# A change to a kernel

A Trainium2 kernel in Tile for eight cores. Each change is traced through the code before it is run; then its result is given, and at the end why.

## The inputs

From the reference program:

~~~python
kernel_name = 'mk_macaron_d1_jaxref_r4_5c4b86'
~~~

The reference program's inputs, by name, type and shape, before any split over the cores:

~~~text
L0_attn_x: bfloat16 [2, 2048, 256]
L0_attn_W_dq: bfloat16 [256, 64]
L0_attn_W_uq: bfloat16 [64, 256]
L0_attn_W_dkv: bfloat16 [256, 64]
L0_attn_W_uk: bfloat16 [64, 256]
L0_attn_W_uv: bfloat16 [64, 256]
L0_attn_W_o: bfloat16 [256, 256]
L0_ffn_wqkv: bfloat16 [2, 256, 1536]
L0_ffn_q_scale: bfloat16 [2, 64]
L0_ffn_k_scale: bfloat16 [2, 64]
L0_ffn_wo: bfloat16 [2, 512, 256]
L0_ffn_ln_g: bfloat16 [2, 256]
L0_ffn_ln_b: bfloat16 [2, 256]
L0_ffn_w1: bfloat16 [2, 256, 1364]
L0_ffn_b1: bfloat16 [2, 1364]
L0_ffn_w2: bfloat16 [2, 682, 256]
L0_ffn_b2: bfloat16 [2, 256]
~~~

## The kernel

This version passes the check below. Parts that the changes do not touch are left out, as marked.

~~~python
import ml_dtypes
import numpy as np
import concourse.bass as bass
from concourse import mybir
A = mybir.ActivationFunctionType
O = mybir.AluOpType
X = mybir.AxisListType.X
F16 = mybir.dt.float16
F32 = mybir.dt.float32
BF = mybir.dt.bfloat16
GROUP = [list(range(8))]
T = 512
HALO = 128
# ... lines 14 to 22 left out
def _tables():
# ... lines 24 to 26 left out
    pos = np.arange(-HALO, T, dtype=np.float64)
    ang = pos[None] * inv[:, None]
    sc = base[:, None] ** ((pos[None] - 192) / 64)
    cq, sq = 8.0 * np.cos(ang) * sc, 8.0 * np.sin(ang) * sc
    ck, sk = np.cos(ang) / sc, np.sin(ang) / sc
    rep = lambda t: np.tile(t, (4, 1))
    rope = np.stack([rep(cq), rep(sq), rep(ck), rep(sk)], 1).astype(np.float32)
    eye = np.eye(128)
    kk, qq = np.arange(128)[:, None], np.arange(128)[None]
    tri = np.where(kk <= qq, 0.0, NEG)
# ... lines 37 to 39 left out
    mats = np.concatenate([m.astype(np.float64) for m in (eye, eye - 1 / 256, -np.ones((128, 128)) / 256, np.ones((128, 128)) / 256, blk, -eye / MSC, tri.T, tri, kbias)], 1)
    return rope.astype(np.float16), mats.astype(ml_dtypes.bfloat16)
class Net:
    def __init__(self, tc, ins, outs, P, PS):
        self.tc, self.nc, self.ins, self.outs, self.P, self.PS = tc, tc.nc, ins, outs, P, PS
    def big(self, dt=F32, shape=None):
        return self.PS.tile(shape or [128, 2, 512], dt, name="big", tag="big", bufs=self.nbig)
    def one(self, dt=F32, shape=None):
        return self.PS.tile(shape or [128, 512], dt, name="one", tag="one", bufs=self.none)
    def tmp(self, shape, dt, tag, bufs=2):
        return self.P.tile(shape, dt, name=tag, tag=tag, bufs=bufs)
    def keep(self, shape, dt, name):
        return self.P.tile(shape, dt, name=name, tag=name, bufs=1)
    def after(self, inst, prev, why):
        self.tc.add_manual_dep(inst.ins, prev.ins.name, mybir.DependencyInfo(mybir.DependencyClass.NoSync, mybir.DependencyReason.DATA), reason=why)
    def setup(self):
        nc, ins, keep = self.nc, self.ins, self.keep
        rope, mats = _tables()
        nc.scalar.preload_act_table_set("natural_log_exp_and_others")
        xin = keep([128, 4, 256], BF, "xin")
        nc.sync.dma_start(out=xin[:], in_=ins["L0_attn_x"].rearrange("a (t p) d -> p (a t) d", p=128))
        self.xin = xin
        matb = keep([128, 1025], BF, "matb")
# ... lines 63 to 65 left out
        self.eyeb, self.cen, self.mcen, self.var1, self.blk, self.meye = [mat(i) for i in range(6)]
        self.triq, self.trik = mat(6), mat(7)
        self.tri2 = matb[:, None, 768:1024].rearrange("p a (b c) -> p a b c", b=2).to_broadcast([128, 2, 2, 128])
        self.raw, self.wqkv, self.wqk = [], [], []
        wsrc = [ins["L0_ffn_wqkv"][l].rearrange("(k p) f -> p k f", p=128) for l in range(2)]
        self.raw = [self.tmp([128, 2, 1024], BF, "raw", 2) for l in range(2)]
        self.wqkv = [keep([128, 2, 512], BF, f"wv{l}") for l in range(2)]
        nc.sync.dma_start(out=self.raw[0][:], in_=wsrc[0][:, :, 0:1024])
        rows = keep([48, 128], BF, "rows")
        nc.gpsimd.memset(rows[:], 0.0)
        for n, r in (("L0_ffn_q_scale", 0), ("L0_ffn_k_scale", 4)):
            nc.gpsimd.dma_start(out=rows[r:r + 4, :].rearrange("r (j d) -> r j d", j=4), in_=ins[n].rearrange("l (h d) -> (l h) d", h=2)[:, None, :].to_broadcast([4, 4, 32]))
        for n, r in (("L0_ffn_ln_g", 8), ("L0_ffn_ln_b", 12), ("L0_ffn_b2", 16)):
            nc.gpsimd.dma_start(out=rows[r:r + 4, :], in_=ins[n].rearrange("l (k p) -> (l k) p", p=128))
        b1d = ins["L0_ffn_b1"]
        for l in range(2):
            for g in range(2):
                nc.gpsimd.dma_start(out=rows[20 + 11 * l + 5 * g:25 + 11 * l + 5 * g, :], in_=b1d[l, 682 * g:682 * g + 640].rearrange("(c p) -> c p", p=128))
            nc.gpsimd.dma_start(out=rows[30 + 11 * l:31 + 11 * l, :].rearrange("r (g f) -> r g f", g=2)[:, :, 0:42], in_=b1d[l:l + 1, :].rearrange("l (g f) -> l g f", g=2)[:, :, 640:682])
        ropef = keep([128, 4, HALO + T], F16, "ropef")
        rope_d = nc.inline_tensor(rope)
        nc.scalar.dma_start(out=ropef[:], in_=rope_d[:, :, :])
        self.ropef = ropef
        cst = keep([128, 4], F32, "cst")
        flag_d = nc.inline_tensor(np.tile(np.array([0, 1, 1, 1, 0, 1, 1, 1], np.float32)[:, None], (1, 128)))
        pid = nc.scalar.partition_id()
        nc.scalar.dma_start(out=cst[:, 3:4], in_=flag_d[bass.ds(pid, 1), :].rearrange("a p -> p a"))
        nc.vector.memset(cst[:, 1:2], 1e-5)
        nc.vector.memset(cst[:, 2:3], 1e-30)
        self.kbias, self.eps, self.tiny, self.flag = cst[:, 0:1], cst[:, 1:2], cst[:, 2:3], cst[:, 3:4]
        nc.scalar.dma_start(out=self.wqkv[0][:], in_=wsrc[0][:, :, 1024:1536])
# ... lines 97 to 103 stand in the diff
        eye16 = keep([128, 128], F16, "eye16")
        nc.vector.tensor_copy(eye16[:], self.eyeb)
        self.eye16 = eye16[:]
        nc.vector.tensor_copy(cst[:, 0:1], matb[:, 1024:1025])
        self.x16 = keep([128, 2, 1 + HALO + T], F16, "x16")
# ... lines 109 to 116 stand in the diff
        self.hT = keep([128, 6, T], F16, "hT")
        nc.gpsimd.memset(self.hT[:, 5, :], 0.0)
        self.load_x()
        self.cols = keep([128, 48], F32, "cols")
        self.colb = keep([128, 48], BF, "colb")
        tp = self.one(BF, [128, 48])
        nc.tensor.transpose(tp[:], rows[:], self.eyeb[0:48, 0:48])
        nc.vector.tensor_copy(self.cols[:], tp[:])
        nc.vector.tensor_copy(self.colb[:], tp[:])
        self.b2 = lambda l, k: self.cols[:, 16 + 2 * l + k:17 + 2 * l + k]
        self.prep_qk(0)
    def prep_qk(self, l):
        nc, keep = self.nc, self.keep
        wp = keep([128, 2, 2, 2, 2, 128], BF, f"wqk{l}")
# ... lines 131 to 145 stand in the diff
        eng.dma_start(out=self.w1b[l][:], in_=ins["L0_ffn_w1"][l].rearrange("(k p) f -> p k f", p=128))
        eng.dma_start(out=self.wo[l][:], in_=ins["L0_ffn_wo"][l].rearrange("(k p) f -> p k f", p=128))
        nc.gpsimd.memset(self.w2[l][:, 5, :], 0.0)
        eng.dma_start(out=self.w2[l][:, 0:5, :], in_=ins["L0_ffn_w2"][l, 0:640].rearrange("(k p) f -> p k f", p=128))
        eng.dma_start(out=self.w2[l][0:42, 5, :], in_=ins["L0_ffn_w2"][l, 640:682])
    def prep_ff(self, l):
        nc, keep, w1b = self.nc, self.keep, self.w1b[l]
        w1 = keep([128, 2, 11, 128], F16, f"w1s{l}")
        w1p = keep([128, 2, 128], BF, f"w1p{l}")
        nc.gpsimd.memset(w1p[:], 0.0)
        for g in range(2):
            nc.gpsimd.tensor_copy(w1p[:, :, 64 * g:64 * g + 42], w1b[:, :, 682 * g + 640:682 * g + 682])
        for k in range(2):
            lg = self.cols[:, 8 + 2 * l + k:9 + 2 * l + k]
            nc.vector.tensor_scalar(w1[:, k, 0:10, :].rearrange("p (g c) f -> p g (c f)", g=2), w1b[:, k, :].rearrange("p (g f) -> p g f", g=2)[:, :, 0:640], lg, None, op0=O.mult)
            nc.vector.tensor_scalar(w1[:, k, 10, :], w1p[:, k, :], lg, None, op0=O.mult)
        pb = self.one()
        for c in range(11):
            for k in range(2):
                if c < 10:
                    o = 128 * c if c < 5 else 682 + 128 * (c - 5)
                    lh = w1b[:, k, o:o + 128]
                else:
                    lh = w1p[:, k, :]
                nc.tensor.matmul(pb[:, c:c + 1], lh, self.colb[:, 12 + 2 * l + k:13 + 2 * l + k], start=(k == 0), stop=(k == 1))
        b1 = keep([128, 11], F32, f"b1{l}")
        nc.vector.tensor_tensor(b1[:], pb[:, 0:11], self.cols[:, 20 + 11 * l:31 + 11 * l], op=O.add)
        self.w1[l], self.b1[l] = w1, b1
    def load_mla(self):
        nc, ins, keep = self.nc, self.ins, self.keep
        wd = keep([128, 2, 128], BF, "wd")
        nc.sync.dma_start(out=wd[:, :, 0:64], in_=ins["L0_attn_W_dq"].rearrange("(k p) f -> p k f", p=128))
        nc.sync.dma_start(out=wd[:, :, 64:128], in_=ins["L0_attn_W_dkv"].rearrange("(k p) f -> p k f", p=128))
        wu = keep([128, 2, 64], BF, "wu")
        wuv = keep([128, 2, 32], BF, "wuv")
        nc.gpsimd.memset(wu[:], 0.0)
        nc.gpsimd.memset(wuv[:], 0.0)
        for h in range(2):
            nc.sync.dma_start(out=wu[0:64, h, 32 * h:32 * h + 16], in_=ins["L0_attn_W_uq"][:, 16 * h:16 * h + 16])
        nc.sync.dma_start(out=wu[64:128, 0, :].rearrange("p (h d) -> p h d", h=2)[:, :, 0:16], in_=ins["L0_attn_W_uk"].rearrange("p (h d) -> p h d", h=2))
        nc.sync.dma_start(out=wuv[64:128, :, 0:16], in_=ins["L0_attn_W_uv"].rearrange("p (h d) -> p h d", h=2))
        nc.gpsimd.tensor_scalar(wu[0:64], wu[0:64], 0.25, None, op0=O.mult)
        woA = keep([128, 2, 256], BF, "woA")
        nc.sync.dma_start(out=woA[:], in_=ins["L0_attn_W_o"].rearrange("(k p) f -> p k f", p=128))
# ... lines 190 to 213 stand in the diff
        nc.gpsimd.tensor_copy(send[:], self.x16[:, :, T:T + 129])
        ev = self.tmp([128, 8, 2, 129], F16, "hev", 1)
        with tc.collective(replica_groups=GROUP, shared_outs=[ev[:]], sems=1) as cc:
            (recv,) = cc.sems
            cc.remote_dma_broadcast_einops(ev[:], send[:], remote_sem=recv, repeat="R p k f -> S p R k f")
            cc.wait_inc(recv, 16, acquire=[ev[:]])
        slot = (nc.vector.partition_id() + 7) % 8
        nc.vector.tensor_scalar(self.x16[:, :, 0:129], ev[:, bass.ds(slot, 1), :, :].rearrange("p a k f -> p (a k) f"), self.flag, None, op0=O.mult)
    def col_exchange(self):
        nc, tc = self.nc, self.tc
        send = self.tmp([128, 2], F16, "csend")
        nc.vector.tensor_copy(send[:, 0:1], self.xm16[:, 1, T:T + 1])
        nc.vector.tensor_copy(send[:, 1:2], self.xm16[:, 1, T:T + 1])
        ev = self.tmp([128, 8, 2], F16, "cev")
        with tc.collective(replica_groups=GROUP, shared_outs=[ev[:]], sems=1) as cc:
            (recv,) = cc.sems
            cc.remote_dma_broadcast_einops(ev[:], send[:], remote_sem=recv, repeat="R p f -> S p R f")
# ... lines 231 to 239 stand in the diff
        for h in range(2):
            nc.tensor.matmul(ss[:], self.blk, sq[:, h, :], start=(h == 0), stop=(h == 1))
        rn = self.tmp([128, w], F32, "rs")
# ... lines 243 to 327 stand in the diff
        for k in range(2):
            nc.tensor.matmul(ps[:], self.xcols(k, 128 * (t - 1), 128), self.wqkv[l][:, k, :], start=(k == 0), stop=(k == 1))
        nc.scalar.activation(self.vA[:, t, :, 0:64], ps[:].rearrange("p (h d) -> p h d", h=8), A.Copy)
    def attend(self, i0):
# ... lines 332 to 353 stand in the diff
            for h in range(8):
                pr = probs[h // 2]
                ov = o[:, h // 4, 65 * (h % 4):65 * (h % 4) + 65]
                for kt in range(2):
                    nc.tensor.matmul(ov, pr[:, 2 * (h % 2) + qi, kt, :], self.vA[:, i0 + qi + kt, h, :], start=(kt == 0), stop=(kt == 1))
            rl = self.tmp([128, 2, 4], F32, "rl")
            og = o[:, :, 0:260].rearrange("p b (h d) -> p b h d", h=4)
            nc.vector.reciprocal(rl[:], og[:, :, :, 64])
            ot = self.tmp([128, 2, 4, 64], F16, "o16")
            nc.vector.tensor_tensor(ot[:], og[:, :, :, 0:64], rl[:, :, :, None].to_broadcast([128, 2, 4, 64]), op=O.mult)
            tp = self.one(F16, [128, 4, 128])
            for k in range(4):
                nc.tensor.transpose(tp[:, k, :], ot[:].rearrange("p b h d -> p (b h d)")[:, 128 * k:128 * k + 128], self.eye16)
            i = i0 + qi
            nc.vector.tensor_copy(self.oT[:, :, 128 * i:128 * i + 128], tp[:])
    def own16(self):
# ... lines 370 to 391 stand in the diff
        c16 = self.keep([128, T], F16, "c16")
        nc.scalar.activation(c16[:], cp[:], A.Copy)
        call = self.tmp([128, 8, T], F16, "wide", 1)
        with tc.collective(replica_groups=GROUP, shared_outs=[call[:]], sems=1) as cc:
            (recv,) = cc.sems
            cc.remote_dma_broadcast_einops(call[:], c16[:], remote_sem=recv, repeat="R p f -> S p R f")
            cc.wait_inc(recv, 16, acquire=[call[:]])
        self.QT = QT = [self.tmp([128, 2048], F16, "QT0", 1), self.tmp([128, 2048], F16, "oT", 1)]
        self.KT = KT = self.keep([128, 2048], F16, "KT")
        self.VT = VT = self.keep([128, 2, 16, 64], BF, "VT")
        wuv = self.wuv[:].rearrange("p h d -> p (h d)")
        for qb in range(4):
            sl = slice(512 * qb, 512 * qb + 512)
            qs = self.big()
            ks = self.one()
            for b in range(2):
                nc.tensor.matmul(ks[64 * b:64 * b + 64, :], self.wu[64:128, 0, :], call[64:128, 4 * b + qb, :], start=True, stop=True)
                for h in range(2):
                    nc.tensor.matmul(qs[64 * b:64 * b + 64, h, :], self.wu[0:64, h, :], call[0:64, 4 * b + qb, :], start=True, stop=True)
            nc.scalar.activation(KT[:, sl], ks[:], A.Identity, bias=self.kbias)
            nc.vector.tensor_copy(QT[0][:, sl], qs[:, 0, :])
            nc.scalar.activation(QT[1][:, sl], qs[:, 1, :], A.Copy)
        for b in range(2):
            for hf in range(2):
                pv = self.one()
                for kt in range(8):
                    nc.tensor.matmul(pv[:, 64 * kt:64 * kt + 64], call[64:128, 4 * b + 2 * hf + kt // 4, 128 * (kt % 4):128 * (kt % 4) + 128], wuv[64:128, :], start=True, stop=True)
                nc.vector.tensor_copy(VT[:, b, 8 * hf:8 * hf + 8, :], pv[:].rearrange("p (t d) -> p t d", t=8))
        nc.gpsimd.memset(VT[:].rearrange("p b t (h d) -> p (b t h) d", h=2)[:, :, 16:17], 1.0)
        self.mp = [self.keep([128, 2, 4, 32], BF, f"mp{i}") for i in range(4)]
        for t in self.mp:
# ... lines 423 to 431 stand in the diff
                    for f in lst[len(lst) * i // n:len(lst) * (i + 1) // n]:
                        f()
        orecv = self.keep([128, 4, 256], F16, "orecv")
        od = self.keep([128, 8, 4, 32], F16, "od")
        with tc.collective(replica_groups=GROUP, shared_outs=[od[:]], sems=1) as cc:
            (recv,) = cc.sems
# ... lines 438 to 444 stand in the diff
                nc.tensor.transpose(tp[:, 128 * t:128 * t + 128], orecv[:, t, 128 * k:128 * k + 128], self.eye16)
            nc.scalar.activation(oT[:, k, :], tp[:], A.Copy)
        ps = self.big()
        for m in range(2):
# ... lines 449 to 461 stand in the diff
                for j in range(2):
                    r = slice(64 * j, 64 * j + 64)
                    nc.tensor.matmul(s[:, j, 0:w], QT[g2][r, 128 * i:128 * i + 128], KT[r, 512 * kb:512 * kb + w], start=True, stop=True, skip_group_check=True)
                if kb == nkb - 1:
                    for j in range(2):
                        nc.tensor.matmul(s[:, j, w - 128:w], self.eyeb, self.triq, start=False, stop=True, skip_group_check=True)
                nc.vector.tensor_reduce(mx[:, 2 * g2:2 * g2 + 2, kb:kb + 1], s[:, :, 0:w], axis=X, op=O.max)
            def fold(nkb=nkb, mx=mx, mp=mp):
                for h in range(2):
                    nc.vector.tensor_reduce(mp[:, h, h::2, 16:17], mx[:, 2 * h:2 * h + 2, 0:nkb], axis=X, op=O.max)
            steps += [lambda kb=kb, g2=g2, f=scores: f(kb, g2) for kb in range(nkb) for g2 in range(2)]
            steps.append(fold)
        def augment():
            q = slice(256 * qb, 256 * qb + 256)
            for h in range(2):
# ... lines 477 to 483 stand in the diff
    def mla_out(self, qb):
        nc, QT, KT, VT = self.nc, self.QT, self.KT, self.VT
# ... lines 486 to 504 stand in the diff
                state["ov"] = self.PS.tile([128, 256], F32, name="acc", tag="acc", bufs=1)
            ov = state["ov"]
            pr = state[m, g2]
            for kk in range(2):
                kt = 2 * m + kk
                lo = 0 if m < last or kk == 0 else 128
                for j in range(2):
                    g = 2 * j + g2
                    nc.tensor.matmul(ov[32 * g:32 * g + 32, lo:256], VT[:, j, kt, 32 * g2:32 * g2 + 32], pr[:, j, 256 * kk:256 * kk + 256 - lo], start=(kt == 0), stop=True, skip_group_check=True)
        def finish():
            of = self.tmp([128, 256], F32, "of", 1)
            nc.scalar.activation(of[:], state["ov"][:], A.Copy)
            tp = self.one(shape=[128, 2, 4, 32])
            for t in range(2):
                nc.tensor.transpose(tp[:, t, :, :].rearrange("p g d -> p (g d)"), of[:, 128 * t:128 * t + 128], self.eye32)
            rl = self.tmp([128, 2, 4], F32, "rl2")
            nc.vector.reciprocal(rl[:], tp[:, :, :, 16])
            qb2, t0 = qb // 2, 2 * (qb % 2)
            for b in range(2):
                dst = self.osend[:, 4 * b + qb2, t0:t0 + 2, :].rearrange("p t (h d) -> p t h d", h=2)
                nc.vector.tensor_tensor(dst, tp[:, :, 2 * b:2 * b + 2, 0:16], rl[:, :, 2 * b:2 * b + 2, None].to_broadcast([128, 2, 2, 16]), op=O.mult)
        units = [(m, g2) for m in range(last + 1) for g2 in range(2)]
# ... lines 527 to 533 left out
        steps.append(finish)
        return steps
    def finish(self):
        nc, tc = self.nc, self.tc
        z = self.tmp([128, 2, T], BF, "zb")
        nc.scalar.activation(z[:], self.x32[:], A.Copy)
        zt = self.keep([128, 4, 256], BF, "zt")
        for t in range(4):
            tp = self.one(BF, [128, 256])
            for k in range(2):
                nc.tensor.transpose(tp[:, 128 * k:128 * k + 128], z[:, k, 128 * t:128 * t + 128], self.eyeb)
            nc.vector.tensor_copy(zt[:, t, :], tp[:])
        every = self.tmp([128, 8, 4, 256], BF, "wide", 1)
        with tc.collective(replica_groups=GROUP, shared_outs=[every[:]], sems=1) as cc:
            (recv,) = cc.sems
            cc.remote_dma_broadcast_einops(every[:], zt[:], remote_sem=recv, repeat="R p t f -> S p R t f")
            cc.wait_inc(recv, 16, acquire=[every[:]])
        nc.sync.dma_start(out=self.outs[0].rearrange("a (s t p) d -> p (a s) t d", p=128, t=4), in_=every[:])
    def load_x(self):
        nc = self.nc
        tp = self.big(BF, [128, 2, 512])
        for t in range(4):
            for k in range(2):
                nc.tensor.transpose(tp[:, k, 128 * t:128 * t + 128], self.xin[:, t, 128 * k:128 * k + 128], self.eyeb)
        nc.vector.tensor_copy(self.x32[:], tp[:])
def kernel(tc, ins, outs):
    with tc.sbuf_pool(name="sb", bufs=1) as P:
        n = Net(tc, ins, outs, P, None)
        def stage(name, nbig, none, *fs):
            with tc.psum_pool(name=name, bufs=1) as PS:
# ... lines 564 to 569 stand in the diff
~~~

## The check

Each version is built for the chip and then run in the instruction-level simulator with its race detector on. The run must end, and the outputs must be finite and agree with the reference within bounds. A version can fail by a data race, a semaphore race, a deadlock, NaN or inf, wrong values, a read of memory that it has not written, or a refusal by the build. The simulator fills memory that was never written with NaN and refuses most reads of bytes that still belong to an earlier tile. Tile gives a tile its slot at its first write; tiles of one tag take their slots in the order in which the code first writes them, while other ready work may be reordered; a deadlock over slots is found when the kernel is built. The race detector takes semaphore waits and drains, with what follows from them, as order. Queue order serves between TensorE's matmuls and transposes, except in the row-tile case below; on another engine it does not order a compute instruction's write after an earlier compute instruction's read, whatever the distance. It also counts as data races, when nothing orders them, two engines on one PSUM bank and 32-partition quadrant, reads included; two matmuls from different row tiles of one tiling mode into one bank and quadrant; and two Pool instructions in which different Q7 cores both read or both write the same 16 partitions, the cores being counted from each operand's start partition. A wait on an engine's compute instruction covers its earlier compute instructions. Most reads of SBUF or PSUM bytes last written under another tensor's name are refused, padding included.

## Change 1, to the kernel above

~~~diff
--- before.py
+++ after.py
@@ -97,7 +97,7 @@
         self.wo = [keep([128, 4, 256], BF, f"wo{l}") for l in range(2)]
         self.w2 = [keep([128, 6, 256], BF, f"w2{l}") for l in range(2)]
         self.w1, self.b1, self.w1b = [None, None], [None, None], [None, None]
-        self.wqk, self.tq, self.tk = [None, None], [None, None], [None, None]
+        self.wqk, self.tab, self.tah = [None, None], [None, None], [None, None]
         self.load_ff(0, nc.sync)
         nc.sync.dma_start(out=self.raw[1][:], in_=wsrc[1][:, :, 0:1024])
         nc.scalar.dma_start(out=self.wqkv[1][:], in_=wsrc[1][:, :, 1024:1536])
@@ -109,8 +109,7 @@
         self.xm16 = keep([128, 2, 1 + T], F16, "xm16")
         self.r32 = keep([128, 2, T], F32, "r32")
         self.x32 = keep([128, 2, T], F32, "x32")
-        self.qT = [keep([128, 2, T], F16, f"qT{p}") for p in range(2)]
-        self.kT = [keep([128, 2, HALO + T], F16, f"kT{p}") for p in range(2)]
+        self.QK = [keep([128, 2, 2, HALO + T], F16, f"QK{p}") for p in range(2)]
         self.vA = keep([128, 5, 8, 65], F16, "vA")
         nc.vector.memset(self.vA[:, 1:5, :, 64:65], 1.0)
         nc.vector.tensor_copy(self.vA[:, 0, :, 64:65], self.flag[:, None, :].to_broadcast([128, 8, 1]))
@@ -131,15 +130,16 @@
         for two in range(2):
             nc.vector.tensor_copy(wp[:].rearrange("p k w q t (h d) -> p (k w q) t h d", h=4)[:, :, two, :, :],
                                   self.raw[l][:].rearrange("p k (w h t d) -> p (k w) h t d", w=4, h=4, t=2)[:, :, :, two, :])
-        tq = keep([128, 2, 2, T], F16, f"tq{l}")
-        tk = keep([128, 2, 2, HALO + T], F16, f"tk{l}")
+        eng = nc.vector if l == 0 else nc.gpsimd
+        tab = keep([128, 2, 2, 2, T], F16, f"tab{l}")
+        tah = keep([128, 2, 2, HALO], F16, f"tah{l}")
         for t in range(2):
             for h in range(2):
-                nc.vector.tensor_scalar(tk[:, t, h, :], self.ropef[:, 2 + t, :], self.cols[:, 4 + 2 * l + h:5 + 2 * l + h], None, op0=O.mult)
-        for t in range(2):
-            for h in range(2):
-                nc.vector.tensor_scalar(tq[:, t, h, :], self.ropef[:, t, HALO:], self.cols[:, 2 * l + h:2 * l + h + 1], None, op0=O.mult)
-        self.wqk[l], self.tq[l], self.tk[l] = wp, tq, tk
+                cq, ck = self.cols[:, 2 * l + h:2 * l + h + 1], self.cols[:, 4 + 2 * l + h:5 + 2 * l + h]
+                eng.tensor_scalar(tab[:, t, h, 0, :], self.ropef[:, t, HALO:], cq, None, op0=O.mult)
+                eng.tensor_scalar(tab[:, t, h, 1, :], self.ropef[:, 2 + t, HALO:], ck, None, op0=O.mult)
+                eng.tensor_scalar(tah[:, t, h, :], self.ropef[:, 2 + t, 0:HALO], ck, None, op0=O.mult)
+        self.wqk[l], self.tab[l], self.tah[l] = wp, tab, tah
     def load_ff(self, l, eng):
         nc, ins = self.nc, self.ins
         self.w1b[l] = self.tmp([128, 2, 1364], BF, "w1b", 1)
@@ -190,24 +190,25 @@
         eye32 = keep([128, 128], F32, "eye32")
         nc.gpsimd.tensor_copy(eye32[:], self.eyeb)
         self.wd, self.wu, self.wuv, self.woA, self.eye32 = wd, wu, wuv, woA, eye32[:]
-    def norm(self, src):
-        nc = self.nc
-        xc = self.big()
+    def norm(self, src, w):
+        nc = self.nc
+        xc = self.big() if w == T else self.one(shape=[128, 2, w])
         for k in range(2):
             nc.tensor.matmul(xc[:, k, :], self.cen, src(k), start=True, stop=False)
             nc.tensor.matmul(xc[:, k, :], self.mcen, src(1 - k), start=False, stop=True)
-        sq = self.tmp([128, 2, T], BF, "sq")
+        sq = self.tmp([128, 2, w], BF, "sq")
         nc.scalar.activation(sq[:], xc[:], A.Square)
-        va = self.one()
+        va = self.one(shape=[128, w])
         for k in range(2):
             nc.tensor.matmul(va[:], self.var1, sq[:, k, :], start=(k == 0), stop=(k == 1))
-        rs = self.tmp([128, T], F32, "rs")
+        rs = self.tmp([128, w], F32, "rs")
         nc.scalar.activation(rs[:], va[:], A.Ln, bias=self.eps)
-        nc.scalar.activation(rs[:], rs[:], A.Exp, scale=-0.5)
-        return xc, rs
-    def normed(self, src, out):
-        xc, rs = self.norm(src)
-        self.nc.vector.tensor_tensor(out, xc[:], rs[:, None, :].to_broadcast([128, 2, T]), op=O.mult)
+        last = nc.scalar.activation(rs[:], rs[:], A.Exp, scale=-0.5)
+        return xc, rs, last
+    def normed(self, src, out, w):
+        xc, rs, last = self.norm(src, w)
+        self.nc.vector.tensor_tensor(out, xc[:], rs[:, None, :].to_broadcast([128, 2, w]), op=O.mult)
+        return last
     def halo_exchange(self):
         nc, tc = self.nc, self.tc
         send = self.tmp([128, 2, 129], F16, "hsend")
@@ -231,9 +232,8 @@
             cc.wait_inc(recv, 16, acquire=[ev[:]])
         slot = (nc.vector.partition_id() + 7) % 8
         nc.vector.tensor_scalar(self.xm16[:, 1, 0:1], ev[:, bass.ds(slot, 1), 0:1].rearrange("p a f -> p (a f)"), self.flag, None, op0=O.mult)
-    def rope(self, ps, dst, tab, n, groups):
-        nc = self.nc
-        w = groups * n
+    def rope(self, ps, w, cos, sin, dst):
+        nc = self.nc
         sq = self.tmp([128, 2, w], BF, "sq")
         nc.scalar.activation(sq[:], ps, A.Square)
         ss = self.one(shape=[128, w])
@@ -243,85 +243,114 @@
         nc.scalar.activation(rn[:], ss[:], A.Ln, bias=self.tiny)
         nc.scalar.activation(rn[:], rn[:], A.Exp, scale=-0.5)
         qn = self.tmp([128, 2, w], F16, "qn")
-        for h in range(2):
-            nc.vector.scalar_tensor_tensor(qn[:, h, :], rn[:], 1e12, ps[:, h, :], op0=O.min, op1=O.mult)
+        nc.vector.scalar_tensor_tensor(qn[:], rn[:, None, :].to_broadcast([128, 2, w]), 1e12, ps, op0=O.min, op1=O.mult)
         m1 = self.tmp([128, 2, w], F16, "m1")
         m2 = self.tmp([128, 2, w], F16, "m2")
-        for h in range(2):
-            v = lambda t: t[:, h, :].rearrange("p (g n) -> p g n", g=groups)
-            c = tab[:, 0, h, None, :].to_broadcast([128, groups, n])
-            s = tab[:, 1, h, None, :].to_broadcast([128, groups, n])
-            nc.vector.tensor_tensor(v(m1), v(qn), c, op=O.mult)
-            nc.gpsimd.tensor_tensor(v(m2), v(qn), s, op=O.mult)
-        for g in range(groups):
-            sl = slice(g * n, g * n + n)
-            nc.vector.tensor_tensor(dst(g)[:, 0, :], m1[:, 0, sl], m2[:, 1, sl], op=O.subtract)
-            nc.vector.tensor_tensor(dst(g)[:, 1, :], m1[:, 1, sl], m2[:, 0, sl], op=O.add)
+        v = lambda t: t[:].rearrange("p h (g n) -> p h g n", g=2)
+        nc.vector.tensor_tensor(v(m1), v(qn), cos, op=O.mult)
+        nc.gpsimd.tensor_tensor(v(m2), v(qn), sin, op=O.mult)
+        dst(0, v(m1)[:, 0], v(m2)[:, 1], O.subtract)
+        dst(1, v(m1)[:, 1], v(m2)[:, 0], O.add)
     def qk_w(self, l, which, p, half, k):
         return self.wqk[l][:, k, which, p, half, :]
     def xcols(self, k, lo, n):
         c = 129 + lo - k
         return self.x16[:, k, c:c + n]
-    def layer(self, l):
-        nc = self.nc
-        for p in range(2):
-            for which, dst, tab, off in ((1, self.kT[p], self.tk[l][:, :, :, HALO:], HALO), (0, self.qT[p], self.tq[l], 0)):
-                ps = self.big()
-                for h in range(2):
-                    for k in range(2):
-                        nc.tensor.matmul(ps[:, h, :], self.qk_w(l, which, p, h, k), self.xcols(k, 0, T), start=(k == 0), stop=(k == 1))
-                self.rope(ps, lambda g, dst=dst, off=off: dst[:, :, off:off + T], tab, T, 1)
-        for t in range(1, 5):
-            self.vproj(l, t)
-        ps = self.big(shape=[128, 2, 256])
+    def proj(self, l, p, hf):
+        nc, o = self.nc, 256 * hf
+        ps = self.big()
+        for h in range(2):
+            for qk in range(2):
+                for k in range(2):
+                    nc.tensor.matmul(ps[:, h, 256 * qk:256 * qk + 256], self.qk_w(l, qk, p, h, k), self.xcols(k, o, 256), start=(k == 0), stop=(k == 1))
+        tab = self.tab[l]
+        def dst(h, a, b, op):
+            nc.vector.tensor_tensor(self.QK[p][:, h, :, HALO + o:HALO + o + 256], a, b, op=op)
+        self.rope(ps[:], 512, tab[:, 0, :, :, o:o + 256], tab[:, 1, :, :, o:o + 256], dst)
+    def proj_halo(self, l):
+        nc = self.nc
+        ps = self.one(shape=[128, 2, 256])
         for h in range(2):
             for p in range(2):
                 for k in range(2):
                     nc.tensor.matmul(ps[:, h, 128 * p:128 * p + 128], self.qk_w(l, 1, p, h, k), self.xcols(k, -HALO, HALO), start=(k == 0), stop=(k == 1))
-        self.rope(ps, lambda g: self.kT[g][:, :, 0:HALO], self.tk[l][:, :, :, 0:HALO], HALO, 2)
+        tah = self.tah[l]
+        def dst(h, a, b, op):
+            for p in range(2):
+                nc.vector.tensor_tensor(self.QK[p][:, h, 1, 0:HALO], a[:, p, :], b[:, p, :], op=op)
+        bc = lambda t: tah[:, t, :, None, :].to_broadcast([128, 2, 2, HALO])
+        self.rope(ps[:], 256, bc(0), bc(1), dst)
+    def layer(self, l):
+        nc = self.nc
+        self.oT = self.tmp([128, 4, T], F16, "oT", 1)
+        self.proj_halo(l)
         self.vproj(l, 0)
-        self.oT = self.tmp([128, 4, T], F16, "oT", 1)
-        for i0 in (2, 0):
-            self.attend(i0)
-        if self.w1[l] is None:
-            if l == 1:
-                self.load_ff(1, nc.sync)
-                self.load_mla()
-            self.prep_ff(l)
-            if l == 0:
-                self.prep_qk(1)
-        wo = self.big()
-        for m in range(2):
+        for hf in range(2):
+            for p in range(2):
+                self.proj(l, p, hf)
+            for t in (1, 2):
+                self.vproj(l, 2 * hf + t)
+            self.attend(2 * hf)
+            self.wo_half(l, hf)
+            if hf == 0 and self.w1[l] is None:
+                self.prep_ff(l)
+                if l == 0:
+                    self.prep_qk(1)
+                    self.load_ff(1, nc.sync)
+                    self.load_mla()
+        self.col_exchange()
+        h16, last = [None, None], None
+        for hf in (1, 0):
+            h16[hf] = self.tmp([128, 2, 256], F16, "h16")
+            o = 256 * hf
+            last = self.normed(lambda k: self.xm16[:, k, 1 - k + o:1 - k + o + 256], h16[hf][:], 256)
+        for hf in (1, 0):
+            last = self.feed(l, hf, h16[hf], last)
+            if hf == 0:
+                pre = nc.scalar.preload_act_table_set("natural_log_exp_and_others")
+                self.after(pre, last, "table set after the last gelu")
+            self.feed_out(l, hf)
+            if hf == 1 and l == 0:
+                self.halo_exchange()
+    def wo_half(self, l, hf):
+        nc, sl = self.nc, slice(256 * hf, 256 * hf + 256)
+        wo = self.one(shape=[128, 2, 256])
+        for m in (1, 0):
             for k in range(4):
-                nc.tensor.matmul(wo[:, m, :], self.wo[l][:, k, 128 * m:128 * m + 128], self.oT[:, k, :], start=(k == 0), stop=(k == 3))
-        for m in (1, 0):
-            nc.vector.tensor_tensor(self.r32[:, m, :], wo[:, m, :], self.r32[:, m, :], op=O.add)
-            nc.scalar.activation(self.xm16[:, m, 1:1 + T], self.r32[:, m, :], A.Copy)
-        self.col_exchange()
-        h16 = self.tmp([128, 2, T], F16, "h16")
-        self.normed(lambda k: self.xm16[:, k, 1 - k:1 - k + T], h16[:])
+                nc.tensor.matmul(wo[:, m, :], self.wo[l][:, k, 128 * m:128 * m + 128], self.oT[:, k, sl], start=(k == 0), stop=(k == 3))
+        nc.vector.tensor_tensor(self.r32[:, :, sl], wo[:], self.r32[:, :, sl], op=O.add)
+        nc.scalar.activation(self.xm16[:, :, 1 + 256 * hf:257 + 256 * hf], self.r32[:, :, sl], A.Copy)
+    def feed(self, l, hf, h16, prev):
+        nc, sl, b1 = self.nc, slice(256 * hf, 256 * hf + 256), self.b1[l]
         mm = lambda c, out: [nc.tensor.matmul(out, self.w1[l][:, k, c, :], h16[:, k, :], start=(k == 0), stop=(k == 1)) for k in range(2)]
-        b1 = self.b1[l]
         for c in (10, 0, 1, 2, 3, 4):
-            gg = self.tmp([128, T], F16, "gg", 3)
+            gg = self.tmp([128, 256], F16, "gg", 3)
+            ps = self.one(shape=[128, 2, 256])
             if c == 10:
-                ps = self.one()
-                mm(10, ps[:])
-                nc.scalar.activation(gg[0:42, :], ps[64:106, :], A.Gelu, bias=b1[64:106, 10:11])
-                nc.vector.scalar_tensor_tensor(self.hT[0:42, 5, :], ps[0:42, :], b1[0:42, 10:11], gg[0:42, :], op0=O.add, op1=O.mult)
+                mm(10, ps[:, 0, :])
+                g = nc.scalar.activation(gg[0:42, :], ps[64:106, 0, :], A.Gelu, bias=b1[64:106, 10:11])
+                nc.vector.scalar_tensor_tensor(self.hT[0:42, 5, sl], ps[0:42, 0, :], b1[0:42, 10:11], gg[0:42, :], op0=O.add, op1=O.mult)
+                if prev is not None:
+                    self.after(g, prev, "gelu after the other table set")
             else:
-                ps = self.big()
                 mm(5 + c, ps[:, 1, :])
                 mm(c, ps[:, 0, :])
-                last = nc.scalar.activation(gg[:], ps[:, 1, :], A.Gelu, bias=b1[:, 5 + c:6 + c])
-                nc.vector.scalar_tensor_tensor(self.hT[:, c, :], ps[:, 0, :], b1[:, c:c + 1], gg[:], op0=O.add, op1=O.mult)
-        pre = nc.scalar.preload_act_table_set("natural_log_exp_and_others")
-        self.after(pre, last, "table set after the last gelu")
-        y = self.big()
+                g = nc.scalar.activation(gg[:], ps[:, 1, :], A.Gelu, bias=b1[:, 5 + c:6 + c])
+                nc.vector.scalar_tensor_tensor(self.hT[:, c, sl], ps[:, 0, :], b1[:, c:c + 1], gg[:], op0=O.add, op1=O.mult)
+                if prev is not None:
+                    self.after(g, prev, "gelu after the other table set")
+        return g
+    def feed_out(self, l, hf):
+        nc, sl = self.nc, slice(256 * hf, 256 * hf + 256)
+        y = self.one(shape=[128, 2, 256])
         for m in range(2):
             for k in range(6):
-                nc.tensor.matmul(y[:, m, :], self.w2[l][:, k, 128 * m:128 * m + 128], self.hT[:, k, :], start=(k == 0), stop=(k == 5))
-            nc.vector.scalar_tensor_tensor(self.r32[:, m, :], y[:, m, :], self.b2(l, m), self.r32[:, m, :], op0=O.add, op1=O.add)
+                nc.tensor.matmul(y[:, m, :], self.w2[l][:, k, 128 * m:128 * m + 128], self.hT[:, k, sl], start=(k == 0), stop=(k == 5))
+            nc.vector.scalar_tensor_tensor(self.r32[:, m, sl], y[:, m, :], self.b2(l, m), self.r32[:, m, sl], op0=O.add, op1=O.add)
+        if l == 0:
+            nc.scalar.activation(self.own16()[:, :, sl], self.r32[:, :, sl], A.Copy)
+        else:
+            nc.vector.scalar_tensor_tensor(self.x32[:, :, sl], self.r32[:, :, sl], 0.5, self.x32[:, :, sl], op0=O.mult, op1=O.add)
     def vproj(self, l, t):
         nc = self.nc
         ps = self.one()
@@ -332,22 +361,18 @@
         nc = self.nc
         probs = []
         for p in range(2):
-            ss = [self.big(), self.big()]
             for jj in range(2):
+                s = self.big()
                 for j in range(2):
-                    nc.tensor.matmul(ss[jj][:, j, :].rearrange("p (a b c) -> p a b c", a=2, b=2), self.eyeb, self.tri2, start=True, stop=True, skip_group_check=True)
-            for qi in range(2):
-                for kt in range(2):
-                    c = 256 * qi + 128 * kt
-                    i = i0 + qi
+                    nc.tensor.matmul(s[:, j, :].rearrange("p (a b c) -> p a b c", a=2, b=2), self.eyeb, self.tri2, start=True, stop=True, skip_group_check=True)
+                for kt, i, c, n in ((i0, i0, 0, 128), (i0 + 1, i0, 128, 256), (i0 + 2, i0 + 1, 384, 128)):
                     for h in range(2):
-                        for g in range(4):
-                            r = slice(32 * g, 32 * g + 32)
-                            nc.tensor.matmul(ss[g // 2][:, g % 2, c:c + 128], self.kT[p][r, h, 128 * (i + kt):128 * (i + kt) + 128],
-                                             self.qT[p][r, h, 128 * i:128 * i + 128], start=False, stop=True, skip_group_check=True)
-            for jj in range(2):
+                        for j in range(2):
+                            r = slice(64 * jj + 32 * j, 64 * jj + 32 * j + 32)
+                            nc.tensor.matmul(s[:, j, c:c + n], self.QK[p][r, h, 1, 128 * kt:128 * kt + 128],
+                                             self.QK[p][r, h, 0, HALO + 128 * i:HALO + 128 * i + n], start=False, stop=True, skip_group_check=True)
                 pr = self.tmp([128, 4, 2, 128], BF, "probs", 7)
-                nc.scalar.activation(pr[:].rearrange("p a b c -> p (a b c)"), ss[jj][:].rearrange("p a b -> p (a b)"), A.Exp)
+                nc.scalar.activation(pr[:].rearrange("p a b c -> p (a b c)"), s[:].rearrange("p a b -> p (a b)"), A.Exp)
                 probs.append(pr)
         for qi in range(2):
             o = self.big()
@@ -370,22 +395,23 @@
         return self.x16[:, :, 129:129 + T]
     def ffn(self):
         nc = self.nc
-        t16 = self.tmp([128, 2, T], F16, "h16")
+        t16 = self.tmp([128, 2, T], F16, "t16", 1)
         nc.scalar.activation(t16[:], self.x32[:], A.Copy)
-        xc, rs = self.norm(lambda k: t16[:, k, :])
-        rb = rs[:, None, :].to_broadcast([128, 2, T])
-        nc.vector.tensor_tensor(self.r32[:], xc[:], rb, op=O.mult)
+        for hf in (1, 0):
+            sl = slice(256 * hf, 256 * hf + 256)
+            xc, rs, _ = self.norm(lambda k: t16[:, k, sl], 256)
+            nc.vector.tensor_tensor(self.r32[:, :, sl], xc[:], rs[:, None, :].to_broadcast([128, 2, 256]), op=O.mult)
+            nc.scalar.activation(self.own16()[:, :, sl], self.r32[:, :, sl], A.Copy)
+            if hf == 1:
+                self.halo_exchange()
         for l in range(2):
-            nc.scalar.activation(self.own16(), self.r32[:], A.Copy)
-            self.halo_exchange()
             self.layer(l)
-        nc.vector.scalar_tensor_tensor(self.x32[:], self.r32[:], 0.5, self.x32[:], op0=O.mult, op1=O.add)
     def mla(self):
         nc, tc = self.nc, self.tc
-        x1 = self.tmp([128, 2, T], F16, "h16")
+        x1 = self.tmp([128, 2, T], F16, "t16", 1)
         nc.scalar.activation(x1[:], self.x32[:], A.Copy)
-        y = self.tmp([128, 2, T], F16, "h16")
-        self.normed(lambda k: x1[:, k, :], y[:])
+        y = self.tmp([128, 2, T], F16, "QT0", 1)
+        self.normed(lambda k: x1[:, k, :], y[:], T)
         cp = self.one()
         for k in range(2):
             nc.tensor.matmul(cp[:], self.wd[:, k, :], y[:, k, :], start=(k == 0), stop=(k == 1))
@@ -423,9 +449,10 @@
             nc.gpsimd.memset(t[:], 0.0)
         self.osend = osend = self.keep([128, 8, 4, 32], F16, "osend")
         work = []
-        for qb in range(9):
-            p1 = self.mla_max(qb) if qb < 8 else []
-            p2 = self.mla_out(qb - 1) if qb else []
+        order = [2, 4, 6, 7, 5, 3, 1, 0]
+        for t in range(9):
+            p1 = self.mla_max(order[t], t) if t < 8 else []
+            p2 = self.mla_out(order[t - 1]) if t else []
             n = max(len(p1), len(p2))
             for i in range(n):
                 for lst in (p2, p1):
@@ -438,7 +465,7 @@
             cc.remote_dma_broadcast_einops(od[:], osend[:], remote_sem=recv, rearrange="R p S t d -> S p R t d")
             cc.wait_inc(recv, 16, acquire=[od[:]])
         nc.vector.tensor_copy(orecv[:].rearrange("p t (r d) -> p r t d", r=8), od[:])
-        oT = self.tmp([128, 2, T], F16, "h16")
+        oT = self.tmp([128, 2, T], F16, "QT0", 1)
         for k in range(2):
             tp = self.one(F16, [128, 512])
             for t in range(4):
@@ -449,13 +476,13 @@
             for k in range(2):
                 nc.tensor.matmul(ps[:, m, :], self.woA[:, k, 128 * m:128 * m + 128], oT[:, k, :], start=(k == 0), stop=(k == 1))
         nc.vector.tensor_tensor(self.x32[:], ps[:], self.x32[:], op=O.add)
-    def mla_max(self, qb):
+    def mla_max(self, qb, turn):
         nc, QT, KT = self.nc, self.QT, self.KT
         steps = []
         for i in (2 * qb, 2 * qb + 1):
             nkb = i // 4 + 1
             mx = self.tmp([128, 4, 4], F32, "mx", 3)
-            mp = self.mp[i % 4]
+            mp = self.mp[2 * (turn % 2) + i % 2]
             def scores(kb, g2, i=i, nkb=nkb, mx=mx):
                 w = 512 if kb < nkb - 1 else 128 * (i % 4 + 1)
                 s = self.big()
@@ -477,7 +504,7 @@
                 qa = self.one(shape=[128, 256])
                 nc.tensor.matmul(qa[:], self.eye16, QT[h][:, q], start=True, stop=True, skip_group_check=True)
                 for t in range(2):
-                    nc.tensor.matmul(qa[:, 128 * t:128 * t + 128], self.mp[(2 * qb + t) % 4][:, h].rearrange("p a b -> p (a b)"), self.meye, start=False, stop=True, skip_group_check=True)
+                    nc.tensor.matmul(qa[:, 128 * t:128 * t + 128], self.mp[2 * (turn % 2) + t][:, h].rearrange("p a b -> p (a b)"), self.meye, start=False, stop=True, skip_group_check=True)
                 nc.scalar.activation(QT[h][:, q], qa[:], A.Copy)
         steps.append(augment)
         return steps
@@ -486,19 +513,20 @@
         last = qb
         state = {}
         def probs(m, g2):
-            s = self.big()
+            s = [self.one(), self.one()]
             w = 512 if m < last else 384
             for kk in range(2):
                 kt = 2 * m + kk
                 lo = 0 if m < last or kk == 0 else 128
                 for j in range(2):
                     r = slice(64 * j, 64 * j + 64)
-                    nc.tensor.matmul(s[:, j, 256 * kk:256 * kk + 256 - lo], KT[r, 128 * kt:128 * kt + 128], QT[g2][r, 256 * qb + lo:256 * qb + 256], start=True, stop=True, skip_group_check=True)
+                    nc.tensor.matmul(s[j][:, 256 * kk:256 * kk + 256 - lo], KT[r, 128 * kt:128 * kt + 128], QT[g2][r, 256 * qb + lo:256 * qb + 256], start=True, stop=True, skip_group_check=True)
                 if m == last:
                     for j in range(2):
-                        nc.tensor.matmul(s[:, j, 256 * kk:256 * kk + 128], self.eyeb, self.trik, start=False, stop=True, skip_group_check=True)
+                        nc.tensor.matmul(s[j][:, 256 * kk:256 * kk + 128], self.eyeb, self.trik, start=False, stop=True, skip_group_check=True)
             pr = self.tmp([128, 2, 512], BF, "probs", 7)
-            nc.scalar.activation(pr[:, :, 0:w], s[:, :, 0:w], A.Exp)
+            for j in range(2):
+                nc.scalar.activation(pr[:, j, 0:w], s[j][:, 0:w], A.Exp)
             state[m, g2] = pr
         def values(m, g2):
             if "ov" not in state:
@@ -564,6 +592,6 @@
                 n.PS, n.nbig, n.none = PS, nbig, none
                 for f in fs:
                     f()
-        stage("ps0", 3, 2, n.setup, n.ffn)
-        stage("ps1", 3, 1, n.mla)
-        stage("ps2", 3, 2, n.ffn, n.finish)
+        stage("ps0", 2, 4, n.setup, n.ffn)
+        stage("ps1", 2, 3, n.mla)
+        stage("ps2", 2, 4, n.ffn, n.finish)
~~~

### Trace

1. The diff, in order.
 - Setup: `tq`/`tk` become `tab`/`tah`; `qT`/`kT` become `QK[p]` `[128,2,2,640]` F16.
 - `prep_qk`: tables are built on Vector for l=0 and on Pool for l=1.
 - `norm`/`normed`: take width `w`; at 256, `xc` is a one-bank "one" tile.
 - `rope`: a single pass over `[128,2,w]`; `proj` handles q and k together, `proj_halo` the halo.
 - `layer`: split into halves; `load_ff(1)` and `load_mla` move earlier; `wo_half`, `feed` and `feed_out` use one-bank tiles.
 - `attend`: one `s` at a time, N=256 in the middle.
 - `ffn`: halves (1, 0), halo exchange after half 1.
 - `mla`: tags `t16` and `QT0`, block order, `mp` index by turn; `mla_out` scores use two "one" tiles.
 - PSUM: 2 big + 4 one; 2 big + 3 one + acc; 2 big + 4 one.

2. Space. PSUM is 2·2+4 = 8 banks in ps0 and ps2, and 4+3+1 = 8 in ps1. SBUF: q/k were 4096+5120 = 9216 B and become 2·5120 = 10240, so +1024. Tables were 4096+5120 per layer and become 8192+1024, equal. `h16` was 2·2048; now 2·1024 plus `t16` 2048, equal. `gg` goes from 3·1024 to 3·512, so −1536. Net −512 B.

3. Are the table operands consistent? `tab[:, t, h, 0]` takes `ropef[:, t, HALO:]` with `cq`; index 1 takes `2 + t` with `ck`. `proj` puts `qk` at columns `256 * qk` with `qk_w(l, qk, ...)`, and the old code used which=1 for k. `v(m1)` is `[128,2,2,256]`, matching `tab[:, 0, :, :, o:o + 256]`. `dst` writes `QK[p][:, h, :, HALO+o:...]`, `[128,2,256]`. In the halo, g is p, n is 128, and `a[:, p, :]` goes to k only. Consistent.

4. Is any part of `QK` read unwritten? The q plane at columns 0:128 is never written. `attend` reads q from `HALO + 128 * i`, at least 128. k is read from column 0 on, written by `proj_halo`. For `attend(0)` the k tiles are 0..2, that is columns 0..383, with `proj` half 0 filling 128..383. For `attend(2)` tiles 2..4 reach column 640, and half 1 has run. Closed.

5. Column layout in `attend`. `pr[:, 2*(h%2)+qi, kt]` sits at 256·qi+128·kt in bank j. The tuples give (k i0, q i0) at 0; (k i0+1, q i0) at 128 and (k i0+1, q i0+1) at 256 by N=256; (k i0+2, q i0+1) at 384. These match. Bank j of one `s` meets only row tile 64·jj+32·j besides the full-array mask, so no two row tiles share it. The next `s` in that slot comes after the Exp read of both banks.

6. V and output projection. `vproj` 0, then 1, 2, then 3, 4. `attend(0)` uses 0..2, `attend(2)` uses 2..4. `oT` columns 0:256 and 256:512 are written before each `wo_half`. Within the `wo` bank, m=1 completes its k=0..3 group before m=0 starts. The Trainium skill's PSUM page states that a starting matmul clears bits over the bank but not data, so the m=1 sums survive. The same holds for `xc` at w=256, the `proj` quarters and `ps` in `feed`.

7. Does `feed_out` collide? Vector reads `y[:, 0, :]` while TensorE could write `y[:, 1, :]`, now the same bank. The framework serializes any same-bank pair of two engines within a tensor, so the m=1 matmuls wait for the Vector read. In `feed`, Gelu is traced after both groups and Vector needs `gg`, so neither ACT and TensorE nor ACT and Vector overlap. In `rope` and `norm`, the Vector read of the bank needs `rn`/`rs`, which come from Square of the same bank. Closed by data.

8. Halo timing. `own16()` is x16 columns 129:641. Half 1 covers 385:641 and `send` takes 512:641, so half 1 suffices. `ffn` runs half 1, then exchange, then half 0 (129:385), disjoint from the received 0:129. For layer 1, `feed_out(0, 1)` writes the half and `layer` then exchanges. Layer 0's last x16 reads are in its `proj` and `vproj`, all earlier, so the write-after-read is tracked. `proj(hf=1)` with k=1 reads from column 384, written by half 0 before layer 1 in program order.

9. `col_exchange` sends xm16 column 512, written by `wo_half(1)`. `normed` half 1 reads 256..512 and half 0 reads 0..256, with column 0 from the exchange. In l=1, `feed_out` updates x32 by half from completed r32, the former whole-tile formula.

10. Weight order. `prep_ff(0)` reads `w1b[0]` before `load_ff(1)` takes the single `w1b` slot; `prep_qk(1)` precedes layer 1. In layer 1, `self.w1[1]` is None, so `prep_ff(1)` runs once. In the second `ffn` both are set, so no keep tile is created twice. `load_mla` runs once, before `mla`.

11. Could slots or the added edges close a cycle? Each `self.after` points to an earlier ACT instruction: half 0's Exp, then the last Gelu of half 1. `h16` needs two slots and has two. `attend` holds 4 of 7 probs. `norm` holds two of four ones. In ps1, `mla_out` takes `s[0]`, `s[1]`; three slots suffice, since older ones leave by their Exp, which needs nothing later. The probs look-ahead lies in left-out lines and is untouched. No cycle.

12. The table set: layer 1's `proj_halo` reads only x16 0:129, so its Ln may become ready during half 0's Gelus. The Trainium skill's ScalarE page says a load is placed before every activation that needs one. That costs time, not values.

13. `mla` tags: `y` in `QT0` is read by the `cp` matmuls before `QT[0]` is first written; the late `oT` in `QT0` follows all attention. Bank reuse in `mla_out`: slot 0 holds j=0 (rows 0–63), later j=1 (rows 64–127). Exp waits for the last matmul of the tile, and the new write waits for Exp, so the row tiles are ordered. Width 384 on the last block covers 0:256 and 256:384, all written.

14. Block order 2, 4, 6, 7, 5, 3, 1, 0 contains each block once. At turn 3, qb=7 folds i=14, 15 into mp[2], mp[3], and `augment` reads 2·1+t, the same. `augment` alters only its own query columns, and `mla_out` follows a turn later. Pool table operands for l=1 are SBUF from partition 0 with a `[P,1]` scalar, so every core stays on its own partitions.

15. Weighing. No fault follows from the printed lines. The riskiest new access is `y[:, 1, :]` written in the bank that Vector reads at m=0, closed by the same-bank serialization of step 7; next is row-tile reuse of the "one" slots, closed by Exp. The forecast is a pass, with left-out scheduling lines as the remaining doubt.

Verdict before the run: it passes the check (chance of passing: 80 in 100).

### Result

The version passed the check.

## Why change 1 passed

A near version read memory that it had not written, or went out of bounds:

~~~text
concourse.bass_interp.WorkerFailure: Worker process crashed during simulation: 1 (exit code 1), 2 (exit code 1), 3 (exit code 1), 4 (exit code 1), 5 (exit code 1), 6 (exit code 1), 7 (exit code 1), 8 (exit code 1)
Worker 1 raised RuntimeError: Attempt to read data for sbuf tensor wo1_136 (id: 16) accessed memory that's uninitialized
(The other workers' errors are in this exception's `raised`, and on stderr.)
~~~

From that version to this one:

~~~diff
--- before.py
+++ after.py
@@ -294,10 +294,9 @@
             self.wo_half(l, hf)
             if hf == 0 and self.w1[l] is None:
-                if l == 1:
-                    self.load_ff(1, nc.sync)
-                    self.load_mla()
                 self.prep_ff(l)
                 if l == 0:
                     self.prep_qk(1)
+                    self.load_ff(1, nc.sync)
+                    self.load_mla()
         self.col_exchange()
         h16, last = [None, None], None
~~~

The place where the near version broke is the layer-1 weight load. `layer` now calls `self.wo_half(l, hf)` in the first half, and that call reads `self.wo[l]` before the `if hf == 0 and self.w1[l] is None:` block below it.

In the near version, `load_ff(1, nc.sync)` sat in that block under `if l == 1`. Layer 1's first `wo_half` therefore read `self.wo[1]`, named `wo1`, before any traced instruction wrote it. The message names `wo1_136` as uninitialized, and the matmuls of `wo_half` are the only printed readers of `self.wo`. The framework tracks dependencies from earlier accesses, so a load traced later cannot feed an earlier read.

This version moves the call under `if l == 0`. `wo[1]` is then filled during layer 0, before `self.layer(1)` is traced. The call also follows `self.prep_ff(l)`, whose reads of `w1b[0]` are thus traced before `load_ff(1)` takes the only `w1b` slot.

The earlier kernel could keep the load under `if l == 1` because its whole-width `wo` matmuls came after that block.

The deciding rule, that the write must be traced before the read, comes from the code's order and the message. The simulator pass shows nothing about a chip run, which was not run.

The trace in hindsight. The forecast was right. Step 10 came nearest: it placed `load_ff(1)` in layer 0 after `prep_ff(0)`, and covered `w1b` and the single creation of keep tiles. It did not ask who writes `wo[1]` before layer 1's first `wo_half`, the risk the near version met; step 6 checked only `oT` and the bank order there. Step 15 ranked same-bank serialization as the riskiest point instead. Step 11 names only two targets of `self.after` and leaves out the table preload's edge to half 0's last Gelu, which also points to an earlier ACT instruction. The byte sums recount to +1024 and −1536, net −512, and PSUM fills 8 banks in each stage. Step 11 rested partly on left-out probs scheduling lines; the pass settles that doubt and the slot-cycle doubt for build and simulator.

To carry over. When a whole-width stage is split into halves and its weight use moves above a conditional load, check for each layer that every weight tile is written in traced order before its first read, and that the load still follows the last read of any single-slot tile it reuses.
